# A change to a kernel

A Trainium2 kernel in raw Bass for eight cores. Each change is traced through the code before it is run; then its result is given, and at the end why.

## The inputs

From the reference program:

~~~python
kernel_name = 'mk_perceiver_d1_seqx_r2_5f099f'
~~~

The reference program's inputs, by name, type and shape, before any split over the cores:

~~~text
x: float32 [32, 64, 512]
ctx_512: float32 [32, 512, 256]
L0_xattn_Wq: float32 [512, 512]
L0_xattn_bq: float32 [512]
L0_xattn_Wk: float32 [256, 512]
L0_xattn_bk: float32 [512]
L0_xattn_Wv: float32 [256, 512]
L0_xattn_bv: float32 [512]
L0_attn_Wq: float32 [512, 512]
L0_attn_bq: float32 [512]
L0_attn_gq: float32 [512]
L0_attn_betaq: float32 [512]
L0_attn_Wk: float32 [512, 512]
L0_attn_bk: float32 [512]
L0_attn_gk: float32 [512]
L0_attn_betak: float32 [512]
L0_attn_Wv: float32 [512, 512]
L0_attn_bv: float32 [512]
L0_attn_gv: float32 [512]
L0_attn_betav: float32 [512]
L0_attn_Wfq: float32 [512, 512]
L0_attn_bfq: float32 [512]
L0_attn_Wfk: float32 [512, 512]
L0_attn_bfk: float32 [512]
L0_attn_ga: float32 [512]
L0_attn_ba: float32 [512]
L0_attn_W1: float32 [512, 2048]
L0_attn_b1: float32 [2048]
L0_attn_W2: float32 [2048, 512]
L0_attn_b2: float32 [512]
L0_ffn_gate_w: float32 [512, 8]
L0_ffn_experts: float32 [8, 512, 512]
~~~

## The kernel

This version passes the check below. Parts that the changes do not touch are left out, as marked.

~~~python
import concourse.bass as bass
from concourse import mybir
from contextlib import ExitStack
CORES = 8
B, NQ, D = 32, 64, 512
BC = B // CORES
NK, KD = 512, 256
H, DH = 16, 32
MLP = 2048
E, SLOTS = 8, 8
P = 128
TOK = BC * NQ
T = TOK // P
BPT = P // NQ
DC, CC, KC = D // P, KD // P, NK // P
HC = P // DH
KVW = P + HC
ROWB = BC * HC
LN_EPS, GATE_MIN, DEN_EPS = 1e-5, 1e-6, 1e-6
SINKHORN_ROUNDS = 8
BS = BPT * SLOTS
R = T * E
UNIT = 1024
STAGES, RING = 8, 8
LAG = 3
U_XQ, U_XK, U_XV, U_Q, U_K, U_V, U_FQ, U_FK, U_MLP = 0, 2, 3, 4, 6, 8, 10, 12, 14
MLP_UNITS = MLP // 256
# ... lines 28 to 30 left out
MLP_ORDER = _order
U_W1 = [U_MLP + MLP_ORDER.index(("w1", u)) for u in range(MLP_UNITS)]
U_W2 = [U_MLP + MLP_ORDER.index(("w2", u)) for u in range(MLP_UNITS)]
EARLY = 3
SKEW = 4
U_EXP = U_MLP + 2 * MLP_UNITS
GATHERED = 5
DENSE = E - GATHERED
U_GATHERED = U_EXP + 2 * DENSE
UNITS = U_EXP + 2 * E
ROUTED = GATHERED * BS
WHOLE = 4
PARTED = GATHERED - WHOLE
PIECES = WHOLE // PARTED
WIDTH = D // PIECES
EXPERT_ORDER = [(e, t) for t in range(T) for e in range(DENSE)]
ADD_ORDER = [EXPERT_ORDER.index((e, t)) for e in range(DENSE) for t in range(T)]
CONST_COLS = {}
_at = 0
for _name, _width in [("ident", P), ("block_mask", KVW), ("off_batch", TOK), ("head_of_row", H), ("row_to_feature", P),
                      ("row_is_bc", BC * DC), ("same_batch", P), ("slot_code", P), ("token_id", 1), ("probe_mask", HC),
                      ("ones", P), ("bias_sign", 1), ("bias_low", 1)]:
    CONST_COLS[_name] = (_at, _at + _width)
    _at += _width
CONST_WIDTH = _at
ROWS = ["gq", "betaq", "gk", "betak", "gv", "betav", "ga", "ba"]
BIASES = ["x_bv", "bq", "bk", "bv", "bfk", "b2"]
COLS = ["x_bq", "x_bk", "bfq", "bfk"]
COL_WIDTH = len(COLS) * DC + MLP // P + DC * E
QUADS = 4
POOL_UNITS = {0, 2, 3, 4, 5, 6, 8, 9, 10, 11, 12, 17, 18, 19} | {u for u in range(20, U_EXP) if u % 3 == 2}
BORROWED = (U_EXP, U_EXP + 1)
NATIVE = frozenset(U_W1[:EARLY])
LOADED = list(range(U_FQ)) + [U_FK, U_FK + 1, U_FQ, U_FQ + 1] + list(range(U_MLP, U_GATHERED))
SPLIT = [u for u in LOADED if u not in NATIVE]
RINGED = [u for u in SPLIT if u not in BORROWED]
FINISHED = list(range(U_FQ)) + [U_FQ, U_FQ + 1, U_FK, U_FK + 1] + list(range(U_MLP, U_GATHERED))
def slot_of(u):
    return RINGED.index(u) % RING
def freed_by(u):
    if u in BORROWED:
        return U_FK + 1
    n = RINGED.index(u)
    return RINGED[n - RING] if n >= RING else -1
def finished(u):
    return FINISHED.index(u) + 1
def splittable(done):
    if done < U_W1[EARLY]:
        return max(STAGES + done, STAGES + U_FK + 1)
    return max(u for u in range(U_GATHERED) if all(freed_by(v) <= done for v in SPLIT if v <= u))
def split_upto(u):
    return SPLIT[:SPLIT.index(u) + 1]
def stage_slot(n):
    return n % STAGES
def in_stage(u):
    return stage_slot(SPLIT.index(u))
def second_half(j):
    return stage_slot(len(SPLIT) + j)
def build(nc, d, out):
    fp32 = mybir.dt.float32
    f32r = mybir.dt.float32r
    bf16 = mybir.dt.bfloat16
    u32 = mybir.dt.uint32
    ALU = mybir.AluOpType
    ACT = mybir.ActivationFunctionType
    AX = mybir.AxisListType.X
    PARTS = ((0, 0), (0, 1), (1, 0))
    ctx = ExitStack()
    with ctx:
        def sb(name, shape, dt=fp32):
            return ctx.enter_context(nc.sbuf_tensor(name, shape, dt))
        def sem(name):
            return ctx.enter_context(nc.semaphore(name))
# ... lines 104 to 122 left out
        G_SLOTS = 4
# ... lines 124 to 131 left out
        HALF = BC * NK * CC
        ctxs = area[:, 0:HALF].rearrange("p (b k c) -> p b k c", b=BC, k=KC)
        ctxT = area[:, HALF:2 * HALF].rearrange("p (c b k) -> p c b k", c=CC, b=BC)
        W = T * D
        at = [0]
        def place(width):
            at[0] += width
            return area[:, at[0] - width:at[0]]
# ... lines 140 to 146 left out
        DENSE_PRODUCTS = DENSE * T
        KEPT = DENSE_PRODUCTS - 4
# ... lines 149 to 176 left out
        lneg = sb("lneg", [P, T, 2])
        lsm = sb("lsm", [P, T, 4])
        s0in = sb("s0in", [P, T, BPT * DC])
        den = sb("den", [P, T, DC, HC])
        gates = sb("gates", [P, R])
        top_v = sb("top_v", [P, BPT, SLOTS])
        top_i = sb("top_i", [P, BPT, SLOTS], u32)
        top_f = sb("top_f", [P, BS])
        best = sb("best", [P, 2, T])
        spare = probs[:, :, :].rearrange("p t k -> p (t k)")
        chosen = spare[:, 0:T * ROUTED].rearrange("p (t r) -> p t r", t=T)
        won = spare[:, T * ROUTED:T * ROUTED + 2 * T * P].rearrange("p (g t r) -> p g t r", g=2, t=T)
        raw_T = xn.rearrange("p t (c q) -> p t c q", c=DC)
        spare_T = pT[:, :, :, :].rearrange("p t k q -> p (t k q)")
        routed = (spare_T[:, 0:D], spare_T[:, D:D + WIDTH])
        def native(u):
            return (g32.rearrange("p s f q -> p (s f q)"), spare, spare_T)[U_W1.index(u)]
        def half(u, w):
            if u in BORROWED:
                return (qT, kT)[u - U_EXP][:, w].rearrange("p c q -> p (c q)")
            return ring[:, slot_of(u), w, :]
        gate_of = sb("gate_of", [P, R])
        NORMS = ["x", "x1", "q", "k", "v", "o", "y"]
        bn = {n: sb("bn_" + n, [P, T, 6]) for n in NORMS}
        mv = {n: sb("mv_" + n, [P, T, 2]) for n in NORMS}
        var_eps = {n: sb("var_eps_" + n, [P, T]) for n in NORMS}
        rstd = {n: sb("rstd_" + n, [P, T]) for n in NORMS}
        banks = ctx.enter_context(nc.psum_tensor("banks", [P, 8, 512], fp32))
        col_inv = banks[:, 1, 2 * R:3 * R]
        row_sum = banks[:, 1, 3 * R:3 * R + T]
        XT_BANKS = {"x": (2, 3), "x1": (2, 3), "o": (6, 4), "y": (6, 7)}
        XT_NTH = {"x": 0, "x1": 1, "o": 2, "y": 3}
        GATE_BANK = 0
        RAW_BANK = 1
        S0_BANKS = (3, 5)
        XQ_BANKS, XK_BANKS = (0, 1, 6, 7), slice(0, 2)
        Q_BANKS, K_BANKS, V_BANKS = (0, 4), (1, 5), (6, 2)
        QT_BANKS, KT_BANKS = (7, 3), (0, 4)
        LOGIT_BANKS, FK_BANKS = QT_BANKS, K_BANKS
        FQ_BANKS = (5, 4)
        KV_PAIRS = ((0, 6), (2, 4))
        ND_PAIRS = (0, 2)
        ON_BANKS = (7, 5)
        H1_BANKS = (0, 1, 7, 5)
        EXPERT_BANKS = (4, 5, 6, 7)
        GATHER_BANKS, ROUTED_BANKS, WON_BANK = (0, 2), (3, 0), 1
        SCATTERS = [(0, 0, PIECES), (1, 0, PIECES // 2), (1, PIECES // 2, PIECES)]
        def piece(n):
            return slice(n * WIDTH, (n + 1) * WIDTH)
        def scattered(t, a, b):
            return banks[:, t * PIECES + a:t * PIECES + b, 0:WIDTH]
        def bank(k):
            return banks[:, k, :]
        def two_banks(k):
            return banks[:, k:k + 2, 0:2 * KVW].rearrange("p a (k w) -> p a k w", k=2)
        def split(ap, n):
            return ap.rearrange("p (a b) -> p a b", a=n)
        def bc(ap, n, shape):
            return ap.unsqueeze(n).broadcast_to(shape)
        def chunks(ap):
            return split(ap, 2)
        def logits_of(t):
            b = bank(LOGIT_BANKS[t])
            return b[:, 0:P], b[:, P:P + 1]
        def scores_of(t):
            b = bank(LOGIT_BANKS[t])
            return b[:, 2 * P:2 * P + H], b[:, 3 * P:3 * P + BPT * DC]
        def q_bank(f):
            return bank(XQ_BANKS[f])[:, 0:TOK]
        def tile_cols(t):
            return slice(t * P, (t + 1) * P)
        in_x = [sem(f"in_x{t}") for t in range(T)]
        in_ident, in_const, in_cols, in_rows, in_bias = (
            sem(n) for n in ("in_ident", "in_const", "in_cols", "in_rows", "in_bias"))
# ... lines 251 to 255 left out
        unit_mm = sem("unit_mm")
# ... lines 257 to 274 left out
        ones_set, zero_done = sem("ones_set"), sem("zero_done")
        tanh_0, tanh_q, pq_ready = sem("tanh_0"), sem("tanh_q"), sem("pq_ready")
        tanh_k, pk_ready = sem("tanh_k"), sem("pk_ready")
        pm_ready, lg_mm, lm_ready, exp_ready = sem("pm_ready"), sem("lg_mm"), sem("lm_ready"), sem("exp_ready")
# ... lines 279 to 290 left out
        def wait_low(eng, u):
            on_pool = u in POOL_UNITS
            eng.wait_ge(lo_pool if on_pool else lo_dve, len([v for v in split_upto(u) if (v in POOL_UNITS) == on_pool]))
        def wait_high(eng, u):
            eng.wait_ge(hi_split, len(split_upto(u)))
        def wait_unit(eng, u):
            if u in NATIVE:
                eng.wait_ge(in_native, 16 * (U_W1.index(u) + 1))
            else:
                eng.wait_ge(in_unit[in_stage(u)], 16 * (SPLIT.index(u) // STAGES + 1))
        NTH = {"x_v": 1, "q": 2, "k": 3, "v": 4, "fk": 5, "w2": 6, "experts": 7}
        LAST_UNIT = {"x_v": U_XV, "q": U_Q + 1, "k": U_K + 1, "v": U_V + 1, "fk": U_FK + 1, "w2": U_EXP - 1}
        def wait_tile(eng, n, t):
            if t == 0:
                eng.wait_ge(tile0_mm, NTH[n])
            else:
                eng.wait_ge(unit_mm, finished(LAST_UNIT[n]))
        def whole(i, j):
            if i == 0:
                return rows[:, 2 * j:2 * j + 2, :] if j < WHOLE else held[:, j - WHOLE]
            return split(stage[:, second_half(j), :], 2)
        def wait_expert(eng, e, t):
            if t == 0:
                eng.wait_ge(tile0_mm, NTH["experts"] + e)
            else:
                eng.wait_ge(unit_mm, U_EXP + 2 * (e + 1))
        def low(eng, u):
            wait_high(eng, u)
            return eng.tensor_tensor(half(u, 1), stage[:, in_stage(u), :], half(u, 0).bitcast(fp32), ALU.subtract)
        block = ctx.enter_context(nc.Block())
        @block.sync
        def _(sp):
            def unit(u):
                if u in NATIVE:
                    if u == U_W1[0]:
                        sp.wait_ge(pT_mm, T)
                        sp.wait_ge(pv_mm, T)
                    sp.dma_start(native(u), d["weights"][u]).then_inc(in_native, 16)
                else:
                    n = SPLIT.index(u)
                    if n >= STAGES:
                        wait_low(sp, SPLIT[n - STAGES])
                    sp.dma_start(stage[:, in_stage(u), :], d["weights"][u]).then_inc(in_unit[in_stage(u)], 16)
# ... lines 334 to 357 left out
            for j in range(GATHERED):
                sp.dma_start(whole(0, j), d["weights"][U_GATHERED + j].rearrange("p (k f) -> p k f", k=2))\
                    .then_inc(in_gathered[0], 16)
            for j in range(GATHERED):
                wait_low(sp, SPLIT[len(SPLIT) + j - STAGES])
                sp.dma_start(whole(1, j), d["weights"][U_GATHERED + GATHERED + j].rearrange("p (k f) -> p k f", k=2))\
                    .then_inc(in_gathered[1], 16)
            for n, (t, a, b) in enumerate(SCATTERS):
# ... lines 366 to 370 left out
        def _(pool):
            count = [0]
            def edge(ins):
                ins.then_inc(pool_chain, 1)
                count[0] += 1
                return count[0]
            def rsqrt(n, t):
                pool.wait_ge(mv_ready[n], t + 1)
                v = edge(pool.tensor_scalar(var_eps[n][:, t:t + 1], mv[n][:, t, 1:2], LN_EPS, None, ALU.add))
                pool.wait_ge(pool_chain, v)
                pool.tensor_tensor(rstd[n][:, t:t + 1], var_eps[n][:, t:t + 1], minus_half[:, :], ALU.pow)\
                    .then_inc(rstd_ready[n], 1)
            done = [0]
            def lows(upto):
                for u in split_upto(upto)[done[0]:]:
                    if u in POOL_UNITS:
                        low(pool, u).then_inc(lo_pool, 1)
                done[0] = len(split_upto(upto))
            def add_norm(t):
                pool.wait_ge(norm_ready["x1"], t + 1)
                pool.tensor_tensor(res[:, t, :], res[:, t, :], xn[:, t, :], ALU.add).then_inc(xn_added[t], 1)
            v = edge(pool.memset(minus_half[:, :], -0.5))
# ... lines 393 to 396 left out
            lows(4)
            rsqrt("x1", 0)
            lows(6)
            rsqrt("x1", 1)
            pool.wait_ge(pv_mm, T)
            pool.memset(sv[:, :, :, P:KVW], 1.0).then_inc(ones_set, 1)
            def residual(t):
                pool.wait_ge(norm_ready["o"], t + 1)
                pool.wait_ge(xn_added[t], 1)
                pool.tensor_tensor(res[:, t, :], res[:, t, :], on[:, t, :], ALU.add).then_inc(res_ready, 1)
# ... lines 407 to 424 left out
            residual(1)
            pool.wait_ge(unit_mm, finished(U_W1[EARLY - 1]))
            pool.memset(won, 0.0).then_inc(won_zeroed, 1)
            lows(U_EXP - 1)
# ... lines 429 to 431 left out
        def _(act):
            done = [0]
            def highs(upto):
                upto = split_upto(min(upto, U_GATHERED - 1))
                for u in upto[done[0]:]:
                    wait_unit(act, u)
                    if freed_by(u) >= 0:
                        act.wait_ge(unit_mm, finished(freed_by(u)))
                    act.copy(half(u, 0), stage[:, in_stage(u), :]).then_inc(hi_split, 1)
                done[0] = max(done[0], len(upto))
            def high_halves(dst, t, bk, mm, nth, ready):
                act.wait_ge(mm, nth)
                for i in range(2):
                    act.copy(dst[:, 0, 2 * i:2 * i + 2, tile_cols(t)], split(bank(bk), DC)[:, 2 * i:2 * i + 2, :])\
                        .then_inc(ready, 1)
            def norm_high(n, t):
                high_halves(xT, t, XT_BANKS[n][t], xT_mm, XT_NTH[n] * T + t + 1, xT_hi)
            highs(0)
            norm_high("x", 0)
# ... lines 451 to 463 left out
            def cross_probs(t):
                act.wait_ge(abias_ready, t + 1)
                act.activation(probs[:, t, :], bank(6 + t), ACT.Exp, bias=abias[:, t:t + 1],
                               accum_out=lsum[:, t:t + 1]).then_inc(probs_ready, 1)
            def probs_copy(t):
                act.wait_ge(pT_mm, t + 1)
                act.copy(pT[:, t], split(bank(2 + t), KC)).then_inc(pT_ready, 1)
            def attended_copy(t):
                act.wait_ge(pv_mm, t + 1)
                act.wait_ge(rl_ready, t + 1)
                act.activation(o32[:, t, :], bank(t)[:, 0:KD], ACT.Copy, scale=rl[:, t:t + 1]).then_inc(o_ready, 1)
            def attended_high(t):
                act.wait_ge(oT_mm, t + 1)
                act.copy(oT[:, 0, :, tile_cols(t)], split(bank(2 + t)[:, 0:CC * P], CC)).then_inc(oT_hi, 1)
# ... lines 478 to 492 left out
            attended_high(1)
            norm_high("x1", 0)
            highs(8)
            norm_high("x1", 1)
            highs(9)
            def queries_high(t):
                high_halves(qT, t, QT_BANKS[t], QT_mm, t + 1, QT_hi)
            def keys_high(t):
                high_halves(kT, t, KT_BANKS[t], KT_mm, t + 1, KT_hi)
            def probe_exp(t):
                act.wait_ge(lm_ready, t + 1)
                lw, s0_exp = logits_of(t)
                act.activation(lw, lw, ACT.Exp, bias=lneg[:, t, 1:2], accum_out=lsm[:, t, 0:1])
                act.activation(s0_exp, lneg[:, t, 1:2], ACT.Exp).then_inc(exp_ready, 1)
            def key_features(t):
                wait_tile(act, "fk", t)
                act.activation(pk[:, t, :], bank(FK_BANKS[t]), ACT.Tanh).then_inc(tanh_k, 1)
            def query_features(u):
                act.wait_ge(unit_mm, finished(U_FQ + u))
                halves = chunks(bank(FQ_BANKS[u]))
                for o in range(2):
                    f = 2 * u + o
                    ins = act.activation(halves[:, o, :], halves[:, o, :], ACT.Tanh, bias=col["bfq"][:, f:f + 1])
                ins.then_inc(tanh_q, 1)
                act.wait_ge(tanh_q, u + 1)
                act.activation(pqT[:, 2 * u:2 * u + 2, :], halves, ACT.Identity, bias=1.0).then_inc(pq_ready, 1)
            def second_blocks(t):
                act.wait_ge(kv_mm, t + 1)
                for h in range(HC):
                    act.activation(kv[:, t * BPT + 1, :, h * DH:(h + 1) * DH].rearrange("p (a k) w -> p a k w", a=2),
                                   two_banks(KV_PAIRS[t][1])[:, :, :, h * DH:(h + 1) * DH], ACT.Copy,
                                   scale=c["block_mask"][:, P + h:P + h + 1]).then_inc(kv_block, 1)
            def attended_T(t):
                act.wait_ge(xn_added[t], 1)
                act.wait_ge(xT_mm, XT_NTH["o"] * T + t + 1)
                act.copy(raw_T[:, t], split(bank(XT_BANKS["o"][t]), DC)).then_inc(a32_ready, 1)
            queries_high(0)
            highs(12)
            keys_high(0)
            highs(13)
            queries_high(1)
            highs(11)
            probe_exp(0)
            key_features(0)
            keys_high(1)
            highs(U_W1[3])
            query_features(0)
            second_blocks(0)
            probe_exp(1)
            highs(U_W1[3] + 1)
            query_features(1)
            highs(U_W1[3] + 2)
            key_features(1)
            attended_T(0)
            second_blocks(1)
            norm_high("o", 0)
            highs(U_W1[3] + 4)
            attended_T(1)
            norm_high("o", 1)
            highs(STAGES + U_FK + 1)
            for u in range(MLP_UNITS):
                act.wait_ge(unit_mm, finished(U_W1[u]))
                if u >= 2:
                    act.wait_ge(g_ready, u - 1)
                for o in range(2):
                    f = 2 * u + o
                    ins = act.activation(g32[:, u % 2, o, :], bank(H1_BANKS[u % 4])[:, o * TOK:(o + 1) * TOK], ACT.Gelu,
                                         bias=b1c[:, f:f + 1])
                ins.then_inc(g_raw, 1)
                highs(splittable(U_W1[u] - (u < EARLY)))
            def raw_copy(t):
                act.wait_ge(raw_mm, t + 1)
                act.copy(raw_T[:, t], split(bank(RAW_BANK), DC)).then_inc(raw_ready, 1)
            raw_copy(0)
            highs(U_GATHERED - 1)
            norm_high("y", 0)
            raw_copy(1)
            norm_high("y", 1)
            def keep(n):
                e, t = EXPERT_ORDER[n]
                wait_expert(act, e, t)
                act.copy(kept[:, n, :], bank(EXPERT_BANKS[n % len(EXPERT_BANKS)])).then_inc(kept_ready, 1)
            for n in range(KEPT):
                keep(n)
            for h, b in enumerate(GATHER_BANKS):
# ... lines 578 to 585 left out
        def _(dve):
            count = [0]
            def edge(ins):
                ins.then_inc(dve_chain, 1)
                count[0] += 1
                return count[0]
            def after(v):
                dve.wait_ge(dve_chain, v)
            done = [0]
            def lows(upto):
                upto = split_upto(min(upto, U_GATHERED - 1))
                for u in upto[done[0]:]:
                    if u not in POOL_UNITS:
                        low(dve, u).then_inc(lo_dve, 1)
                done[0] = max(done[0], len(upto))
            def stats(n, t, ap):
                after(edge(dve.bn_stats(bn[n][:, t, :], ap)))
                dve.bn_aggr(mv[n][:, t, :], bn[n][:, t, :]).then_inc(mv_ready[n], 1)
            def norm(n, t, out_, in_):
                dve.wait_ge(rstd_ready[n], t + 1)
                dve.tensor_scalar(out_, in_, mv[n][:, t, 0:1], rstd[n][:, t:t + 1], ALU.subtract, ALU.mult)\
                    .then_inc(norm_ready[n], 1)
            def like(vector, ap):
                return split(vector, DC) if len(ap.shape) == 3 else vector
            def centre(n, t, out_, in_, gain):
                dve.wait_ge(mv_ready[n], t + 1)
                return edge(dve.scalar_tensor_tensor(out_, in_, mv[n][:, t, 0:1], like(row[gain], in_), ALU.subtract, ALU.mult))
            def scale(n, t, out_, in_, shift, centred):
                after(centred)
                dve.wait_ge(rstd_ready[n], t + 1)
                dve.scalar_tensor_tensor(out_, in_, rstd[n][:, t:t + 1], like(row[shift], in_), ALU.mult, ALU.add)\
                    .then_inc(norm_ready[n], 1)
            def low_halves(dst, t, bk, hi, nth, ready):
                dve.wait_ge(hi, 2 * nth + 2)
                for i in range(2):
                    dve.tensor_tensor(dst[:, 1, 2 * i:2 * i + 2, tile_cols(t)], split(bank(bk), DC)[:, 2 * i:2 * i + 2, :],
                                      dst[:, 0, 2 * i:2 * i + 2, tile_cols(t)].bitcast(fp32), ALU.subtract)\
                        .then_inc(ready, 1)
            def norm_low(n, t):
                low_halves(xT, t, XT_BANKS[n][t], xT_hi, XT_NTH[n] * T + t, xT_lo)
            dve.memset(idle[:, :], 0.0).then_inc(idle_ready, 1)
            for t in range(T):
# ... lines 628 to 655 left out
            dve.wait_ge(tanh_0, 1)
            after(edge(dve.tensor_scalar(phi0[:, :], phi0[:, :], 1.0, None, ALU.add)))
            zk_done = edge(dve.tensor_tensor(zero_key[:, :, :], bc(phi0[:, :], 2, [P, DC, HC]),
                                             bc(c["block_mask"][:, P:KVW], 1, [P, DC, HC]), ALU.mult))
            def attended_low(t):
                dve.wait_ge(oT_hi, t + 1)
                dve.tensor_tensor(oT[:, 1, :, tile_cols(t)], split(bank(2 + t)[:, 0:CC * P], CC),
                                  oT[:, 0, :, tile_cols(t)].bitcast(fp32), ALU.subtract).then_inc(oT_lo, 1)
# ... lines 664 to 670 left out
            wait_tile(dve, "x_v", 0)
            stats("x1", 0, bank(4))
            norm("x1", 0, xn[:, 0, :], bank(4))
            attended_low(1)
            dve.wait_ge(norm_ready["x1"], 1)
            dve.tensor_tensor(res[:, 0, :], bank(4), xn[:, 0, :], ALU.add).then_inc(xn_added[0], 1)
            norm_low("x1", 0)
            wait_tile(dve, "x_v", 1)
            dve.tensor_tensor(res[:, 1, :], bank(5), res[:, 1, :], ALU.add).then_inc(x1_ready, 1)
            dve.wait_ge(x1_ready, 1)
            stats("x1", 1, res[:, 1, :])
            norm("x1", 1, xn[:, 1, :], res[:, 1, :])
            lows(7)
            PROJ_BANKS = {"q": Q_BANKS, "k": K_BANKS, "v": V_BANKS}
            def project(n, t):
                wait_tile(dve, n, t)
                stats(n, t, bank(PROJ_BANKS[n][t]))
            def queries(t):
                b = bank(Q_BANKS[t])
                scale("q", t, qn[:, t, :], b, "betaq", centre("q", t, b, b, "gq"))
            def keys(t):
                b = bank(K_BANKS[t])
                scale("k", t, kn[:, t, :], b, "betak", centre("k", t, b, b, "gk"))
            def values(t):
                b = split(bank(V_BANKS[t]), DC)
                scale("v", t, sv[:, t, :, 0:P], b, "betav", centre("v", t, b, b, "gv"))
            def queries_low(t):
                low_halves(qT, t, QT_BANKS[t], QT_hi, t, QT_lo)
            def keys_low(t):
                low_halves(kT, t, KT_BANKS[t], KT_hi, t, KT_lo)
            def probes(t):
                pairs = slice(t * BPT, (t + 1) * BPT)
                dve.wait_ge(QT_mm, t + 1)
                v = edge(dve.tensor_reduce(probe[:, :, pairs], bank(QT_BANKS[t]).rearrange("p (c b q) -> p c b q", c=DC, b=BPT),
                                           AX, ALU.add))
                dve.wait_ge(zeroed, 1)
                after(v)
                dve.tensor_tensor(pm[:, t, :, t * BPT * HC:(t + 1) * BPT * HC].rearrange("p c (b h) -> p c b h", b=BPT),
                                  bc(probe[:, :, pairs], 3, [P, DC, BPT, HC]),
                                  c["probe_mask"].unsqueeze(1).unsqueeze(1).broadcast_to([P, DC, BPT, HC]), ALU.mult)\
                    .then_inc(pm_ready, 1)
            def probe_max(t):
                lw, _ = logits_of(t)
                dve.wait_ge(lg_mm, t + 1)
                after(edge(dve.tensor_tensor(lw, lw, c["off_batch"][:, tile_cols(t)], ALU.add)))
                after(edge(dve.tensor_reduce(lneg[:, t, 0:1], lw, AX, ALU.max)))
                dve.tensor_scalar(lneg[:, t, 1:2], lneg[:, t, 0:1], 0.0, -1.0, ALU.max, ALU.mult).then_inc(lm_ready, 1)
            def probe_scores(t):
                lw, s0_exp = logits_of(t)
                dve.wait_ge(exp_ready, t + 1)
                after(edge(dve.tensor_tensor(lsm[:, t, 2:3], lsm[:, t, 0:1], s0_exp, ALU.add)))
                after(edge(dve.reciprocal(lsm[:, t, 3:4], lsm[:, t, 2:3])))
                dve.tensor_scalar(lm[:, tile_cols(t)], lw, lsm[:, t, 3:4], None, ALU.mult)
                mine = slice(t * BPT * DC, (t + 1) * BPT * DC)
                dve.scalar_tensor_tensor(s0in[:, t, :], s0_exp.broadcast_to([P, BPT * DC]), lsm[:, t, 3:4],
                                         c["row_is_bc"][:, mine], ALU.mult, ALU.mult).then_inc(score_ready, 1)
            def weighted_keys(t):
                score, by_batch = scores_of(t)
                dve.wait_ge(ex_mm, t + 1)
                after(zk_done)
                s0_done = edge(dve.tensor_tensor(
                    s0kv[:, t * BPT:(t + 1) * BPT], bc(by_batch.rearrange("p (b c) -> p b c", b=BPT), 3, [P, BPT, DC, HC]),
                    zero_key[:, :, :].unsqueeze(1).broadcast_to([P, BPT, DC, HC]), ALU.mult))
                dve.wait_ge(tanh_k, t + 1)
                by_head = pk[:, t, :].rearrange("p (h e) -> p h e", h=H)
                dve.scalar_tensor_tensor(by_head, by_head, 1.0, bc(score, 2, [P, H, DH]), ALU.add, ALU.mult).then_inc(pk_ready, 1)
                return s0_done
            def blocks(t, s0_done):
                dve.wait_ge(kv_mm, t + 1)
                after(s0_done)
                for bt in range(BPT):
                    first = 0 if bt == 0 else P
                    if bt == 1:
                        dve.wait_ge(kv_block, HC * (t + 1))
                    found = two_banks(KV_PAIRS[t][bt])
                    sums = found[:, :, :, P:KVW]
                    after(edge(dve.tensor_tensor(sums, sums, s0kv[:, t * BPT + bt].rearrange("p (a k) h -> p a k h", a=2), ALU.add)))
                    dve.tensor_tensor(
                        kv[:, t * BPT + bt, :, first:KVW].rearrange("p (a k) w -> p a k w", a=2), found[:, :, :, first:KVW],
                        c["block_mask"][:, first:KVW].unsqueeze(1).unsqueeze(1).broadcast_to([P, 2, 2, KVW - first]), ALU.mult)\
                        .then_inc(kv_ready, 1)
            def products(t):
                return two_banks(ND_PAIRS[t])
            def inverses(t):
                dve.wait_ge(nd_mm, t + 1)
                after(edge(dve.tensor_scalar(den[:, t, :, :].rearrange("p (a k) h -> p a k h", a=2),
                                             products(t)[:, :, :, P:KVW], DEN_EPS, None, ALU.add)))
                return edge(dve.reciprocal(den[:, t, :, :], den[:, t, :, :]))
            def attended(t):
                after(inverses(t))
                for a in range(2):
                    v = edge(dve.tensor_tensor(
                        bank(ON_BANKS[t])[:, a * 256:(a + 1) * 256].rearrange("p (k h e) -> p k h e", k=2, h=HC),
                        products(t)[:, a, :, 0:P].rearrange("p k (h e) -> p k h e", h=HC),
                        bc(den[:, t, 2 * a:2 * a + 2, :], 3, [P, 2, HC, DH]), ALU.mult))
                after(v)
                stats("o", t, bank(ON_BANKS[t]))
            def attended_norm(t):
                b = bank(ON_BANKS[t])
                scale("o", t, on[:, t, :], b, "ba", centre("o", t, b, b, "ga"))
            project("q", 0)
            dve.wait_ge(in_rows, 16)
            norm_low("x1", 1)
            queries(0)
            project("k", 0)
            keys(0)
            project("q", 1)
            queries_low(0)
            probes(0)
            queries(1)
            keys_low(0)
            project("k", 1)
            lows(13)
            keys(1)
            probe_max(0)
            queries_low(1)
            project("v", 0)
            probe_scores(0)
            keys_low(1)
            values(0)
            s0_done = weighted_keys(0)
            probes(1)
            project("v", 1)
            values(1)
            probe_max(1)
            blocks(0, s0_done)
            probe_scores(1)
            attended(0)
            s0_done = weighted_keys(1)
            attended_norm(0)
            blocks(1, s0_done)
            norm_low("o", 0)
            attended(1)
            attended_norm(1)
            norm_low("o", 1)
            lows(STAGES + U_FK + 1)
            for u in range(MLP_UNITS):
                dve.wait_ge(g_raw, u + 1)
                if u >= G_SLOTS:
                    dve.wait_ge(unit_mm, U_W2[u - G_SLOTS] + 1)
                after(edge(dve.tensor_copy(gT[:, u % G_SLOTS, 0], g32[:, u % 2])))
                dve.tensor_tensor(gT[:, u % G_SLOTS, 1], g32[:, u % 2], gT[:, u % G_SLOTS, 0].bitcast(fp32), ALU.subtract)\
                    .then_inc(g_ready, 1)
                lows(splittable(U_W1[u] - (u < EARLY)))
            def x2(t):
                wait_tile(dve, "w2", t)
                dve.wait_ge(res_ready, t + 1)
                dve.tensor_tensor(res[:, t, :], bank(2 + t), res[:, t, :], ALU.add).then_inc(x2_ready, 1)
                dve.wait_ge(x2_ready, t + 1)
                stats("y", t, res[:, t, :])
            def y_norm(t):
                norm("y", t, y[:, t, :], res[:, t, :])
            def gate_mean(t):
                dve.wait_ge(rstd_ready["y"], t + 1)
                dve.tensor_scalar(mean_part[:, t, :], gate_sum[:, :], mv["y"][:, t, 0:1], rstd["y"][:, t:t + 1], ALU.mult, ALU.mult)\
                    .then_inc(mean_ready, 1)
            def gate_values(t):
                dve.wait_ge(mean_ready, t + 1)
                dve.wait_ge(gl_mm, t + 1)
                return edge(dve.scalar_tensor_tensor(gates[:, t * E:(t + 1) * E], bank(GATE_BANK)[:, t * E:(t + 1) * E],
                                                     rstd["y"][:, t:t + 1], mean_part[:, t, :], ALU.mult, ALU.subtract))
            dve.wait_ge(gs_mm, 1)
            after(edge(dve.tensor_copy(gate_sum[:, :], bank(GATE_BANK)[:, T * E:(T + 1) * E])))
            x2(0)
            y_norm(0)
            gate_mean(0)
            lows(U_GATHERED - 2)
            gate_values(0)
            lows(U_GATHERED - 1)
            norm_low("y", 0)
            x2(1)
            gate_mean(1)
            after(gate_values(1))
            dve.tensor_scalar(gates[:, :], gates[:, :], GATE_MIN, None, ALU.max).then_inc(gates_ready, 1)
            y_norm(1)
            for r in range(SINKHORN_ROUNDS):
# ... lines 847 to 863 left out
            for b in range(BPT):
                v = edge(dve.tensor_scalar(top_f[0:R, b * SLOTS:(b + 1) * SLOTS], top_i[0:R, b, :], float(b * NQ), None, ALU.add))
            after(v)
            dve.tensor_tensor(split(picks[0:R], R), bc(top_f[0:R, :], 1, [R, R, BS]), bc(c["ident"][0:R, 0:R], 2, [R, R, BS]),
                              ALU.mult).then_inc(picks_ready, 1)
            dve.wait_ge(picks_mm, 1)
            slots = split(bank(1)[:, 0:T * P], T)
            dve.tensor_scalar(chosen, slots[:, :, DENSE * BS:E * BS], c["token_id"], None, ALU.is_equal).then_inc(chosen_ready, 1)
            after(edge(dve.scalar_tensor_tensor(wcode, slots, c["token_id"], bc(c["slot_code"], 1, [P, T, P]),
                                                ALU.is_equal, ALU.mult)))
            after(edge(dve.tensor_reduce(best[:, 0, :], wcode, AX, ALU.max)))
            after(edge(dve.tensor_scalar(best[:, 1, :], best[:, 0, :], 0.5, None, ALU.max)))
            after(edge(dve.tensor_tensor(wcode, wcode, bc(best[:, 1, :], 2, [P, T, P]), ALU.is_equal)))
            dve.wait_ge(won_zeroed, 1)
# ... lines 878 to 890 left out
            for i, n in enumerate(ADD_ORDER):
                e, t = EXPERT_ORDER[n]
                if n < KEPT:
                    dve.wait_ge(kept_ready, n + 1)
                    product = kept[:, n, :]
                else:
                    wait_expert(dve, e, t)
                    product = bank(EXPERT_BANKS[n % len(EXPERT_BANKS)])
# ... lines 899 to 909 left out
        def _(pe):
            ident = c["ident"]
            def keep_clock(n, bk=7):
                for _ in range(n):
                    pe.matmul(bank(bk), idle[:, 0:P], idle[:, :], start=True, stop=True)
            def transposes(bk, in_, n):
                for k in range(n):
                    ins = pe.transpose(bank(bk)[:, k * P:(k + 1) * P], in_(k), ident)
                return ins
            BY_OUTPUT = [(o, part, k) for o in range(2) for part in PARTS for k in range(DC)]
            BY_PART = [(o, part, k) for part in PARTS for o in range(2) for k in range(DC)]
            BY_INPUT = [(o, part, 2 * i + k) for i in range(2) for o in range(2) for part in PARTS for k in range(2)]
            def chunks_of(bk):
                return [bank(bk)[:, o * TOK:(o + 1) * TOK] for o in range(2)]
            def stationary(u, outs, x, ready=lambda l, k: None, order=BY_OUTPUT):
                wait_high(pe, u)
                met, done = set(), [0, 0]
# ... lines 927 to 938 left out
            def add_bias(out_, n, first=True):
                i = BIASES.index(n)
                at, q = i // QUADS * D, i % QUADS * DH
                pe.wait_ge(bias_ready, i // QUADS + 1)
                pe.matmul(out_, ones_r[q:q + 2, :], bias[q:q + 2, at:at + D], start=first, stop=False)
            def moving(u, out_, x, first=False, last=True, between=lambda k: None, ready=lambda l: None):
                wait_high(pe, u)
                for n, (w, l) in enumerate(PARTS):
                    if w == 0:
                        ready(l)
                    else:
                        wait_low(pe, u)
                    for k in range(2):
                        ins = pe.matmul(out_, x(l, k), half(u, w)[:, k * D:(k + 1) * D],
                                        start=(first and k == 0 and n == 0), stop=(last and k == 1 and n == len(PARTS) - 1))
                        between(2 * n + k)
                return ins
            def projection(u, t, bks, xT_, bias_=None, ready=lambda l, i: None, between=lambda: None, within=lambda k: None):
                if bias_ is not None:
                    add_bias(bank(bks[t]), bias_)
                for i in range(2):
                    ins = moving(u + i, bank(bks[t]), lambda l, k: xT_[:, l, 2 * i + k, tile_cols(t)], last=(i == 1),
                                 ready=lambda l: ready(l, i), between=lambda k: within(6 * i + k))
                    if t == T - 1:
                        ins.then_inc(unit_mm, 1)
                    if i == 0:
                        between()
                if t == 0:
                    ins.then_inc(tile0_mm, 1)
            def norm_transposes(n, t, bk, src, mm):
                pe.wait_ge(norm_ready[n], t + 1)
                transposes(bk, lambda k: src[:, t, k * P:(k + 1) * P], DC).then_inc(mm, 1)
            def x_transposes(n, t, src):
                norm_transposes(n, t, XT_BANKS[n][t], src, xT_mm)
            def half_ready(n, t, i, l=1):
                pe.wait_ge(xT_lo if l == 1 else xT_hi, 2 * (XT_NTH[n] * T + t) + i + 1)
            def both_ready(n):
                def ready(l, k):
                    if k % 2 == 0:
                        half_ready(n, T - 1, k // 2, l)
                return ready
            pe.wait_ge(idle_ready, 1)
            keep_clock(10)
            pe.wait_ge(in_ident, 16)
            for t in range(T):
                x_transposes("x", t, xn)
            keep_clock(3)
            for u in range(2):
                stationary(U_XQ + u, [q_bank(2 * u + o) for o in range(2)], xT, both_ready("x") if u == 0 else lambda l, k: None,
                           BY_PART if u == 0 else BY_OUTPUT)
            def by_key_bias(chunks):
                for t in range(T):
                    for k in chunks:
                        for l in range(2):
                            ins = pe.matmul(bank(S0_BANKS[t])[:, 0:2], qT[:, l, k, tile_cols(t)], bk_pair[:, k, :],
                                            start=(k == 0 and l == 0), stop=(k == DC - 1 and l == 1))
                return ins
            pe.wait_ge(vec_pairs, 1)
            pe.wait_ge(qT_lo, 2)
            by_key_bias(range(2))
            stationary(U_XK, [banks[:, XK_BANKS][:, o, 0:TOK] for o in range(2)], qT, lambda l, k: pe.wait_ge((qT_hi, qT_lo)[l], k + 1), BY_INPUT)
            by_key_bias(range(2, DC)).then_inc(s0_mm, 1)
            pe.wait_ge(in_ctxT, 16)
# ... lines 1002 to 1009 left out
            def probs_transposes(t):
                pe.wait_ge(probs_ready, t + 1)
                transposes(2 + t, lambda k: probs[:, t, k * P:(k + 1) * P], KC).then_inc(pT_mm, 1)
            def probs_context(t, chunks=range(KC)):
                pe.wait_ge(in_ctx[t], 16)
                pe.wait_ge(pT_ready, t + 1)
                for k in chunks:
                    for bt in range(BPT):
                        ins = pe.matmul(bank(t)[bt * NQ:(bt + 1) * NQ, 0:KD], pT[:, t, k, bt * NQ:(bt + 1) * NQ],
                                        ctxs[:, t * BPT + bt, k, :], start=(k == 0), stop=(k == KC - 1))
                if k == KC - 1:
                    ins.then_inc(pv_mm, 1)
            def attended_transposes(t):
                pe.wait_ge(o_ready, t + 1)
                transposes(2 + t, lambda k: o32[:, t, k * P:(k + 1) * P], CC).then_inc(oT_mm, 1)
            def attended_values(t):
                moving(U_XV, bank(4 + t), lambda l, k: oT[:, l, k, tile_cols(t)],
                       ready=lambda l: pe.wait_ge((oT_hi, oT_lo)[l], t + 1))\
                    .then_inc(unit_mm if t == T - 1 else tile0_mm, 1)
            probs_transposes(0)
            pe.matmul(bank(4), ident, res[:, 0, :], start=True, stop=False)
# ... lines 1031 to 1041 left out
            add_bias(bank(V_BANKS[0]), "bv")
            x_transposes("x1", 0, xn)
            attended_values(1)
            pe.wait_ge(xn_added[0], 1)
            add_bias(bank(Q_BANKS[1]), "bq")
            def query_transposes(t):
                norm_transposes("q", t, QT_BANKS[t], qn, QT_mm)
            def key_transposes(t):
                norm_transposes("k", t, KT_BANKS[t], kn, KT_mm)
            def probe_logits(t):
                pe.wait_ge(pm_ready, t + 1)
                pe.wait_ge(KT_lo, 2 * (t + 1))
                lw, _ = logits_of(t)
                for l in range(2):
                    for k in range(DC):
                        ins = pe.matmul(lw[k * DH:(k + 1) * DH, :], pm[:, t, k, :], kT[:, l, k, tile_cols(t)].bitcast(fp32),
                                        start=(l == 0), stop=(l == 1))
                ins.then_inc(lg_mm, 1)
            def token_scores(t):
                pe.wait_ge(score_ready, t + 1)
                score, by_batch = scores_of(t)
                pe.matmul(score, lm[:, tile_cols(t)], c["head_of_row"], start=True, stop=True)
                pe.matmul(by_batch, c["row_to_feature"], s0in[:, t, :], start=True, stop=True).then_inc(ex_mm, 1)
            def key_features(t, within=lambda k: None):
                if t == 1:
                    pe.wait_ge(pq_ready, 1)
                projection(U_FK, t, FK_BANKS, kT, "bfk", ready=lambda l, i: pe.wait_ge((KT_hi, KT_lo)[l], 2 * t + i + 1),
                           within=within)
            def query_features(u):
                if u == 1:
                    pe.wait_ge(KT_lo, 2 * T)
                stationary(U_FQ + u, chunks_of(FQ_BANKS[u]), qT, lambda l, k: pe.wait_ge((QT_hi, QT_lo)[l], 2 + k // 2 + 1))
            def keys_by_values(t):
                pe.wait_ge(ones_set, 1)
                pe.wait_ge(norm_ready["v"], t + 1)
                pe.wait_ge(pk_ready, t + 1)
                if t == 1:
                    pe.wait_ge(pq_ready, 2)
                for k in range(DC):
                    for bt in range(BPT):
                        ins = pe.matmul(bank(KV_PAIRS[t][bt] + k // 2)[:, (k % 2) * KVW:(k % 2 + 1) * KVW],
                                        pk[bt * NQ:(bt + 1) * NQ, t, k * P:(k + 1) * P], sv[bt * NQ:(bt + 1) * NQ, t, k, :],
                                        start=True, stop=True)
                ins.then_inc(kv_mm, 1)
            def by_queries(t):
                pe.wait_ge(pq_ready, 2)
                pe.wait_ge(kv_ready, BPT * (t + 1))
                pe.wait_ge(kv_block, HC * (t + 1))
                for k in range(DC):
                    for bt in range(BPT):
                        b = t * BPT + bt
                        ins = pe.matmul(bank(ND_PAIRS[t] + k // 2)[bt * NQ:(bt + 1) * NQ, (k % 2) * KVW:(k % 2 + 1) * KVW],
                                        pqT[:, k, b * NQ:(b + 1) * NQ], kv[:, b, k, :], start=True, stop=True)
                ins.then_inc(nd_mm, 1)
            def early_up(u, t):
                wait_unit(pe, U_W1[u])
                pe.wait_ge(a32_ready, t + 1)
                for o in range(2):
                    for k in range(DC):
                        at = k * 256 + o * P
                        ins = pe.matmul(bank(H1_BANKS[u])[:, o * TOK + t * P:o * TOK + (t + 1) * P],
                                        native(U_W1[u])[:, at:at + P], raw_T[:, t, k, :],
                                        start=(k == 0), stop=(k == DC - 1))
                if t == T - 1:
                    ins.then_inc(unit_mm, 1)
            projection(U_Q, 0, Q_BANKS, xT, ready=lambda l, i: half_ready("x1", 0, i, l))
            add_bias(bank(V_BANKS[1]), "bv")
            projection(U_K, 0, K_BANKS, xT, between=lambda: x_transposes("x1", 1, xn))
            projection(U_Q, 1, Q_BANKS, xT, ready=lambda l, i: half_ready("x1", 1, i, l))
            query_transposes(0)
            projection(U_K, 1, K_BANKS, xT, "bk")
            key_transposes(0)
            projection(U_V, 0, V_BANKS, xT)
            query_transposes(1)
            probe_logits(0)
            key_features(0)
            key_transposes(1)
            projection(U_V, 1, V_BANKS, xT)
            token_scores(0)
            query_features(0)
            keys_by_values(0)
            probe_logits(1)
            query_features(1)
            token_scores(1)
            key_features(1, within=lambda k: by_queries(0) if k == 2 else None)
            keep_clock(4, 6)
            keys_by_values(1)
            x_transposes("o", 0, on)
            early_up(0, 0)
            by_queries(1)
            for u in range(1, EARLY):
                early_up(u, 0)
            pe.wait_ge(mv_ready["o"], T)
            add_bias(bank(2), "b2")
            x_transposes("o", 1, on)
            add_bias(bank(3), "b2")
            for u in range(EARLY):
                early_up(u, 1)
            def down(u, t, between=lambda k: None):
                last = u == MLP_UNITS - 1
                ins = moving(U_W2[u], bank(2 + t), lambda l, k: gT[:, u % G_SLOTS, l, k, tile_cols(t)], last=last, between=between)
                if t == T - 1:
                    ins.then_inc(unit_mm, 1)
                elif last:
                    ins.then_inc(tile0_mm, 1)
            for what, u in MLP_ORDER[EARLY:-SKEW]:
                if what == "w1":
                    if u >= 4:
                        pe.wait_ge(g_raw, u - 3)
                    stationary(U_W1[u], chunks_of(H1_BANKS[u % 4]), xT,
                               lambda l, k: half_ready("o", T - 1, k // 2, l) if k % 2 == 0 else None)
                else:
                    pe.wait_ge(g_ready, u + 1)
                    for t in range(T):
                        down(u, t)
            def raw_transposes(t):
                pe.wait_ge(x2_ready, t + 1)
                transposes(RAW_BANK, lambda k: res[:, t, k * P:(k + 1) * P], DC).then_inc(raw_mm, 1)
            def gate_logits(t):
                pe.wait_ge(raw_ready, t + 1)
                for k in range(DC):
                    ins = pe.matmul(bank(GATE_BANK)[:, t * E:(t + 1) * E], raw_T[:, t, k, :], gw[:, k, :],
                                    start=(k == 0), stop=(k == DC - 1))
                ins.then_inc(gl_mm, 1)
# ... lines 1166 to 1178 left out
            FIRST_ROUND, PER_ROUND = 14, 6
            LAST_ROUND = FIRST_ROUND + PER_ROUND * (SINKHORN_ROUNDS - 1)
            def routing(n):
# ... lines 1182 to 1188 left out
                if rest == 0 and 0 <= r < SINKHORN_ROUNDS:
                    if r == 0:
                        pe.wait_ge(gates_ready, 1)
                    else:
                        pe.wait_ge(sink_done, r)
                    pe.matmul(bank(1)[:, 0:R], c["same_batch"], gates[:, :], start=True, stop=True).then_inc(cs_mm, 1)
# ... lines 1195 to 1200 left out
            def dense(n, i):
                e, t = EXPERT_ORDER[n]
                if i == 0 and n >= len(EXPERT_BANKS):
                    pe.wait_ge(kept_ready, n - len(EXPERT_BANKS) + 1)
                ins = moving(U_EXP + 2 * e + i, bank(EXPERT_BANKS[n % len(EXPERT_BANKS)]),
                             lambda l, k: xT[:, l, 2 * i + k, tile_cols(t)],
                             first=(i == 0), last=(i == 1), between=lambda k: routing(12 * n + 6 * i + k),
                             ready=lambda l: half_ready("y", t, i, l))
                if t == T - 1:
                    ins.then_inc(unit_mm, 1)
                elif i == 1:
                    ins.then_inc(tile0_mm, 1)
# ... lines 1213 to 1224 left out
            S = T * BS
            def slots_of(j, k):
                return routedT[:, k, j * S:(j + 1) * S]
# ... lines 1228 to 1235 left out
            pe.wait_ge(won_ready, 2 * T)
            transposes(WON_BANK, lambda n: won[:, n // T, n % T, :], 2 * T).then_inc(won_mm, 1)
            for i in range(2):
                for k in range(2):
# ... lines 1240 to 1248 left out
            def from_whole(t, pieces):
                for n in pieces:
                    pe.matmul(scattered(t, n, n + 1)[:, 0, :], wonT[:, 0, t, :], routed[0][:, piece(n)], start=True, stop=False)
            def from_parted(t):
                for n in range(PIECES):
                    mine = slice(n * P // PIECES, (n + 1) * P // PIECES)
                    ins = pe.matmul(scattered(t, n, n + 1)[:, 0, :], wonT[mine, 1, t, :], routed[1][mine, :], start=False, stop=True)
                ins.then_inc(scatter_mm, 1)
# ... lines 1257 to 1263 left out
def constants():
# ... lines 1265 to 1267 left out
    def put(name, value):
        a, b = CONST_COLS[name]
        cc[:, a:b] = value
    heads = p[:, None] // DH == np.arange(HC)[None, :]
    chunk, rest = p // DH, p % DH
    b, hd, real = rest // HC % BC, rest % HC, rest < ROWB
    put("ident", np.eye(P))
    put("block_mask", np.concatenate([p[:, None] // DH == p[None, :] // DH, heads], 1))
    put("off_batch", np.where(b[:, None] == np.arange(TOK)[None, :] // NQ, 0.0, -1e30))
    put("head_of_row", real[:, None] & ((chunk * HC + hd)[:, None] == np.arange(H)[None, :]))
    put("row_to_feature", real[:, None] & (hd[:, None] == p[None, :] // DH))
    put("row_is_bc", real[:, None] & ((b * DC + chunk)[:, None] == np.arange(BC * DC)[None, :]))
    put("same_batch", p[:, None] // NQ == p[None, :] // NQ)
    put("bias_sign", np.where(p % DH == 0, 1.0, np.where(p % DH == 1, -1.0, 0.0))[:, None])
    put("bias_low", (p % DH == 1)[:, None])
    put("slot_code", (p % SLOTS * E + p // BS + 1)[None, :])
    put("token_id", p[:, None])
    put("probe_mask", heads / (NQ * DH ** 0.5))
    put("ones", 1.0)
    return cc
def kernel(**inputs):
# ... lines 1289 to 1293 left out
    def stationary(w):
        return [w[:, j:j + 256].reshape(4, P, 256).transpose(1, 0, 2).reshape(P, UNIT) for j in range(0, w.shape[1], 256)]
    def moving(w):
        return [w[j:j + 256].reshape(2, P, 512).transpose(1, 0, 2).reshape(P, UNIT) for j in range(0, w.shape[0], 256)]
# ... lines 1298 to 1306 left out
    def by_feature(v):
        return v.reshape(-1, P).T
    def vector(n):
        return a["L0_xattn_" + n[2:]] if n.startswith("x_") else a["L0_attn_" + n]
# ... lines 1311 to 1319 left out
    for core in range(CORES):
# ... lines 1321 to 1327 left out
    d = {n[3:]: nc.dram_tensor(n, v.shape, _mybir.dt.from_np(v.dtype), kind="ExternalInput").ap()
         for n, v in maps[0].items()}
    out = nc.dram_tensor("out", (T, P, D), _mybir.dt.float32, kind="ExternalOutput").ap()
# ... lines 1331 to 1334 left out
~~~

## The check

Each version is built for the chip and then run in the instruction-level simulator with its race detector on. The run must end, and the outputs must be finite and agree with the reference within bounds. A version can fail by a data race, a semaphore race, a deadlock, NaN or inf, wrong values, a read of memory that it has not written, or a refusal by the build. The simulator fills memory that was never written with NaN and refuses most reads of bytes that still belong to an earlier tile. The race detector takes semaphore waits and drains, with what follows from them, as order. Queue order serves between TensorE's matmuls and transposes, except in the row-tile case below; on another engine it does not order a compute instruction's write after an earlier compute instruction's read, whatever the distance. It also counts as data races, when nothing orders them, two engines on one PSUM bank and 32-partition quadrant, reads included; two matmuls from different row tiles of one tiling mode into one bank and quadrant; and two Pool instructions in which different Q7 cores both read or both write the same 16 partitions, the cores being counted from each operand's start partition. A wait on an engine's compute instruction covers its earlier compute instructions. Most reads of SBUF or PSUM bytes last written under another tensor's name are refused, padding included.

## Change 1, to the kernel above

~~~diff
--- before.py
+++ after.py
@@ -64,7 +64,7 @@
 LOADED = list(range(U_FQ)) + [U_FK, U_FK + 1, U_FQ, U_FQ + 1] + list(range(U_MLP, U_GATHERED))
 SPLIT = [u for u in LOADED if u not in NATIVE]
 RINGED = [u for u in SPLIT if u not in BORROWED]
-FINISHED = list(range(U_FQ)) + [U_FQ, U_FQ + 1, U_FK, U_FK + 1] + list(range(U_MLP, U_GATHERED))
+FINISHED = list(range(U_FQ)) + [U_FQ, U_FK, U_FK + 1, U_FQ + 1] + list(range(U_MLP, U_GATHERED))
 def slot_of(u):
     return RINGED.index(u) % RING
 def freed_by(u):
@@ -540,11 +540,11 @@
             second_blocks(0)
             probe_exp(1)
             highs(U_W1[3] + 1)
+            key_features(1)
             query_features(1)
+            second_blocks(1)
             highs(U_W1[3] + 2)
-            key_features(1)
             attended_T(0)
-            second_blocks(1)
             norm_high("o", 0)
             highs(U_W1[3] + 4)
             attended_T(1)
@@ -795,12 +795,12 @@
             probe_max(1)
             blocks(0, s0_done)
             probe_scores(1)
+            s0_done = weighted_keys(1)
             attended(0)
-            s0_done = weighted_keys(1)
+            blocks(1, s0_done)
             attended_norm(0)
-            blocks(1, s0_done)
+            attended(1)
             norm_low("o", 0)
-            attended(1)
             attended_norm(1)
             norm_low("o", 1)
             lows(STAGES + U_FK + 1)
@@ -1075,8 +1075,6 @@
                 pe.wait_ge(ones_set, 1)
                 pe.wait_ge(norm_ready["v"], t + 1)
                 pe.wait_ge(pk_ready, t + 1)
-                if t == 1:
-                    pe.wait_ge(pq_ready, 2)
                 for k in range(DC):
                     for bt in range(BPT):
                         ins = pe.matmul(bank(KV_PAIRS[t][bt] + k // 2)[:, (k % 2) * KVW:(k % 2 + 1) * KVW],
@@ -1121,15 +1119,15 @@
             query_features(0)
             keys_by_values(0)
             probe_logits(1)
+            key_features(1)
+            token_scores(1)
             query_features(1)
-            token_scores(1)
-            key_features(1, within=lambda k: by_queries(0) if k == 2 else None)
+            keys_by_values(1)
+            by_queries(0)
             keep_clock(4, 6)
-            keys_by_values(1)
+            by_queries(1)
             x_transposes("o", 0, on)
-            early_up(0, 0)
-            by_queries(1)
-            for u in range(1, EARLY):
+            for u in range(EARLY):
                 early_up(u, 0)
             pe.wait_ge(mv_ready["o"], T)
             add_bias(bank(2), "b2")
~~~

### Trace

1. Hunks in order.
- `FINISHED` becomes ..., `U_FQ`=10, `U_FK`=12, 13, 11: the `unit_mm` thresholds.
- ACT: `key_features(1)` moves ahead of `query_features(1)`, and `second_blocks(1)` ahead of `highs(U_W1[3] + 2)`. Touches `pk`, `pqT`, `kv` and banks 4 and 5.
- DVE: `weighted_keys(1)` precedes `attended(0)`; `blocks(1)` and `attended(1)` also move up.
- PE `keys_by_values`: `pe.wait_ge(pq_ready, 2)` for t=1 is removed.
- PE order becomes `key_features(1)`, `token_scores(1)`, `query_features(1)`, `keys_by_values(1)`, `by_queries(0)`, `keep_clock`, `by_queries(1)`, transposes, and the early ups.

2. Do the `unit_mm` counts match? Units 0 to 9 give 10, and `query_features(0)` gives 11. `projection` increments for t=1 only: unit 12 gives 12 and unit 13 gives 13. `query_features(1)` gives 14. The new list yields finished(10)=11, finished(12)=12, finished(13)=13 and finished(11)=14. This agrees, taking the increment in the left-out part of `stationary` as one per unit. `wait_tile(act, "fk", 1)` waits for 13, which is reached before `query_features(1)` on PE.

3. Is borrowed memory freed too early? `freed_by(U_EXP)` is 13, whose threshold is now 13, while `query_features(1)` still reads `qT` until 14. ACT reaches U_EXP=30 only in the MLP loop or later. It has by then passed `act.wait_ge(unit_mm, finished(U_W1[u]))`, at least 15. That earlier wait in ACT's stream closes it.

4. Bank 5, `key_features(1)` after `query_features(0)`: `FQ_BANKS[0]`=5 and `FK_BANKS[1]`=5. ACT's Tanh and Identity on bank 5 end with `then_inc(pq_ready, 1)`. PE executes `if t == 1: pe.wait_ge(pq_ready, 1)` before the bias matmul. Closed.

5. `token_scores(1)` writes bank 3 after `score_ready` 2, which follows the DVE and ACT work on the logits. `query_features(1)` writes bank 4, formerly `KT_BANKS[1]`. `pe.wait_ge(KT_lo, 2 * T)` waits for 4, past both halves' reads by DVE, and these follow ACT's copies. Closed.

6. `keys_by_values(1)`: `KV_PAIRS[1]` = (2, 4). k=0, bt=0 writes bank 2; k=0, bt=1 writes bank 4; k=1 uses the same two banks; k=2 and k=3 write banks 3 and 5. The old holders are:
- Bank 2: values(1), covered by `norm_ready["v"]` 2.
- Bank 3: scores read by `weighted_keys(1)`, covered by `pk_ready` 2.
- Bank 5: ACT's fk Tanh for t=1, `tanh_k` 2, awaited by DVE before it raises `pk_ready` 2. Covered.
- Bank 4: `query_features(1)`, `FQ_BANKS[1]`=4.

7. Who orders ACT's use of bank 4 before the k=0, bt=1 matmul? ACT waits `unit_mm` 14, runs two Tanh activations in place over `chunks(bank(4))`, waits `tanh_q` 2, reads the bank again with Identity into `pqT`, and raises `pq_ready` to 2. PE's waits at `keys_by_values(1)` are `ones_set` 1, `norm_ready["v"]` 2 and `pk_ready` 2.
Does `pk_ready` 2 imply the query Tanh? DVE's `weighted_keys(1)` waits `ex_mm` 2 and `tanh_k` 2. ACT raises `tanh_k` to 2 in `key_features(1)`, which now stands before `query_features(1)`. A wait on an instruction covers only earlier ones, so it says nothing about the later Tanh. `ex_mm` 2 comes from `token_scores(1)`, before PE even issues `query_features(1)`. No wait on `pq_ready` 2 remains until `by_queries(0)`, after all sixteen... corrected in the next step.

8. The count is DC × BPT = 4 × 2 = 8 matmuls; of these, two (k=0, 1 with bt=1) write bank 4. Each writes all 128 output partitions with `start=True`. ACT reads and writes the same bank and quadrants, columns 0 to 511, against PE columns 0 to 263. The Trainium skill's PSUM page requires engines sharing a bank and quadrant to be guarded by a semaphore, and bytes here also overlap. PE cannot run behind ACT by construction: ACT's Tanh starts only when PE's `query_features(1)` completes, and PE's next instructions are exactly these matmuls. The pair is unordered.

9. Could a hang come first? ACT reaches `key_features(1)` after `kv_mm` 1, `lm_ready` 2 and unit 18's load. PE needs only `pq_ready` 1 there. DVE's `weighted_keys(1)` needs `tanh_k` 2, which ACT supplies without `nd_mm`. `by_queries(0)` needs `kv_ready` 2 and `kv_block` 4, both supplied before `attended(0)`. `blocks(1)` needs `kv_mm` 2, already issued. `by_queries(1)` needs `kv_ready` 4, supplied after `attended(0)`. No cycle appears.

10. `keep_clock(4, 6)` writes bank 6 after `by_queries(0)` waited for `kv_ready` and `kv_block`, which end the reads of KV pair 6. The transposes into bank 6 follow on PE. Closed.

11. Forecast: the bank 4 pair of step 8 is unordered on every schedule and is met before any value comparison. Overwritten query features would be a consequence. A data race is expected.

Verdict before the run: it fails with a data race (chance of passing: 4 in 100).

### Result

The version failed with a data race.

~~~text
PsumBankConflict: PSUM bank conflict (core 0): Activation READ(banks) and the earlier PE WRITE(banks) both use PSUM bank 4, partitions 0-31, and nothing orders them: the earlier instruction is PE instruction #368 and engine Activation is only synchronized with PE instructions through #364.
Prior Instruction I-1518 :  PE Matmult out=[dt.float32@banks_set+2180:[[4096, 128], [1, 132]]] in=[dt.float32@area_set+528084:[[8192, 64], [1, 132]], dt.float32@area_set+530144:[[8192, 64], [1, 128]]] start_tensor_calc=True stop_tensor_calc=True tile_size=(64, 128) tile_position=(64, 0) 
Current Instruction I-383 : ACT Activation wait:S[unit_mm]>=14 out=[dt.float32@banks_set+2048:[[4096, 128], [1, 256]]] in=[dt.float32@banks_set+2048:[[4096, 128], [1, 256]], dt.float32@cols_set+10:[[64, 128], [1, 1]], 1, 0] func=ActivationFunctionType.Tanh 
~~~

## Trying a fix

Steps 7 and 8 found this fault. PE #368, I-1518, writes 132 columns of bank 4 from offset 2180: k=1, bt=1 of `keys_by_values(1)`. ACT I-383, a Tanh of `query_features(1)`, is ordered after PE only through #364. The removed wait for `pq_ready` 2 must return.

~~~diff
--- before.py
+++ after.py
@@ -1076,4 +1076,6 @@
                 pe.wait_ge(norm_ready["v"], t + 1)
                 pe.wait_ge(pk_ready, t + 1)
+                if t == 1:
+                    pe.wait_ge(pq_ready, 2)
                 for k in range(DC):
                     for bt in range(BPT):
~~~

`pq_ready` 2 follows both Tanh activations and the Identity on bank 4, so PE cannot overwrite it before they end. The risk is a hang or a second race in the new order. ACT needs only `unit_mm` 14 there, which PE raises before the restored wait, and `key_features(1)` already stands ahead of it on ACT. The other banks that `keys_by_values(1)` and `by_queries` write are covered by `norm_ready`, `pk_ready`, `kv_ready` and `kv_block`. The left-out lines leave a small doubt. Chance of passing: 93 in 100.

The patched version passed the check.

The run confirms that the restored wait orders the pair on bank 4 and that the new order passes; nothing ran on a chip. The patch cures the fault. It takes back one deleted wait and gives up the overlap of `keys_by_values(1)` with ACT's query features. The first bt=0 product, in bank 2, could precede the wait. In the forecast, "ACT needs only `unit_mm` 14 there" is false: it also waits for `tanh_q` 2, which ACT raises itself.

## Why change 1 failed

The deciding rule is the checker's: two engines on one PSUM bank and quadrant must be ordered, whichever comes first. The Trainium skill's PSUM page agrees, and reports wrong read data for such collisions. Before the change, the deleted wait for `pq_ready` 2 covered both the Tanh activations and the Identity. On a chip the results could be wrong too, since the matmuls could overwrite query features that ACT has not yet read (not run).

The trace in hindsight. The forecast was right. Step 7 decided it, by finding that `tanh_k` 2 precedes the query Tanh and that no `pq_ready` 2 wait remains in time.

Step 7 is false in "after all sixteen": the matmuls number 4 × 2 = 8, as step 8 corrects. Step 8 is false in "PE cannot run behind ACT by construction": PE also waits for `pk_ready` 2, which DVE may raise late, so the writes may land before, during or after ACT's reads.

Step 9 is too narrow in "PE needs only `pq_ready` 1 there": PE's `key_features(1)` also waits for `KT_hi`, `KT_lo` and the weight halves. Its finding of no cycle is borne out by the patched version, which ran to the end with the wait restored.

Step 2 rested on the left-out end of `stationary`; the message fits its count, since ACT's wait for 14 reaches the PE instruction just before the eight matmuls. Step 9's "unit 18's load" rested on the left-out `_order`. The patched version showed no second fault.

To carry over. When a reorder comes with a deleted wait, list every PSUM bank the following matmuls write, including the `+ k // 2` neighbours, and check for each bank that at least one remaining wait, directly or through other waits, follows the other engine's last access to the same quadrants of that bank in its new instruction order.
